# Halved first adapter up-product, ReLU and down-product at the start; halved sum and store of the final output tile at the end

A Trainium2 kernel in raw Bass, reviewed for correctness before it was run.

## The reference

~~~python
import numpy as np
import jax
import jax.numpy as jnp
def _softmax(x, axis=-1):
    return jax.nn.softmax(x, axis=axis)
def _gelu(x):
    return jax.nn.gelu(x, approximate=True)
def _silu(x):
    return jax.nn.silu(x)
def _sigmoid(x):
    return jax.nn.sigmoid(x)
def _layernorm(x, axis=-1, eps=1e-05):
    m = jnp.mean(x, axis=axis, keepdims=True)
    v = jnp.var(x, axis=axis, keepdims=True)
    return (x - m) / jnp.sqrt(v + eps)
def _scatter_add(tgt, idx, src, axis=0):
    return tgt.at[idx].add(src)
def _segment_sum(src, seg, n):
    return jax.ops.segment_sum(src, seg, n)
kernel_name = 'mk_cond_resid_d2_seqx_r2_c74ad0'
def setup_inputs(seed: int=0):
    np.random.seed(seed)
    _w = jnp.asarray
    def _rec_inputs():
        import jax
        import jax.numpy as jnp
        _rk = jax.random.key(seed)
        x = -7.109e-05 + 0.9999 * jax.random.normal(jax.random.fold_in(_rk, 1), (16, 512, 512), jnp.float32)
        _lenS = 512 - jax.random.randint(jax.random.fold_in(_rk, 7), (16,), 0, max(1, 512 // 4) + 1, jnp.int32)
        _lenS2 = 512 - jax.random.randint(jax.random.fold_in(_rk, 8), (16,), 0, max(1, 512 // 4) + 1, jnp.int32)
        itok_B_0_8 = jax.random.randint(jax.random.fold_in(_rk, 11), (16,), 0, 9, jnp.int32)
        itok_B_0_7 = jax.random.randint(jax.random.fold_in(_rk, 12), (16,), 0, 8, jnp.int32)
        return (x, itok_B_0_8, itok_B_0_7)
    x, itok_B_0_8, itok_B_0_7 = _rec_inputs()
    def _L0_cond_setup():
        import jax, jax.numpy as jnp
        import numpy as np
        LN_EPS = 1e-05
        key = jax.random.key(seed)
        ks = jax.random.split(key, 8)
        B, S, H, A, L = (32, 1024, 512, 128, 10)
        return {'hidden_states': jax.random.normal(ks[0], (B, S, H), dtype=jnp.float32), 'language_ids': jax.random.randint(ks[1], (B,), 0, L, dtype=jnp.int64), 'W1': jax.random.normal(ks[2], (L, H, A), dtype=jnp.float32) * (1.0 / np.sqrt(H)), 'b1': jnp.zeros((L, A), dtype=jnp.float32), 'W2': jax.random.normal(ks[3], (L, A, H), dtype=jnp.float32) * (1.0 / np.sqrt(A)), 'b2': jnp.zeros((L, H), dtype=jnp.float32), 'gamma': jnp.ones((L, H), dtype=jnp.float32), 'beta': jnp.zeros((L, H), dtype=jnp.float32)}
    _L0_cond_all = _L0_cond_setup()
    _L0_cond_in = {k: v for k, v in _L0_cond_all.items() if k in ('W1', 'b1', 'W2', 'b2', 'gamma', 'beta')}
    del _L0_cond_all
    def _L1_cond_setup():
        import jax, jax.numpy as jnp
        import numpy as np
        IN, HID, OUT, PART, E = (512, 2048, 512, 128, 8)
        B, N = (16, 1024)
        key = jax.random.key(seed)
        ks = jax.random.split(key, 8)
        s1 = 1.0 / np.sqrt(IN)
        s2 = 1.0 / np.sqrt(HID)
        return {'x': jax.random.normal(ks[0], (B, N, IN), dtype=jnp.float32), 'indices': jax.random.randint(ks[1], (B,), 0, E, dtype=jnp.int64), 'W1': jax.random.uniform(ks[2], (IN, HID), jnp.float32, -s1, s1), 'b1': jax.random.uniform(ks[3], (HID,), jnp.float32, -s1, s1), 'W2': jax.random.uniform(ks[4], (HID, OUT - PART), jnp.float32, -s2, s2), 'b2': jax.random.uniform(ks[5], (OUT - PART,), jnp.float32, -s2, s2), 'We': jax.random.uniform(ks[6], (E, HID, PART), jnp.float32, -s2, s2), 'be': jax.random.uniform(ks[7], (E, PART), jnp.float32, -s2, s2)}
    _L1_cond_all = _L1_cond_setup()
    _L1_cond_in = {k: v for k, v in _L1_cond_all.items() if k in ('W1', 'b1', 'W2', 'b2', 'We', 'be')}
    del _L1_cond_all
    return {'x': x, 'itok_B_0_8': itok_B_0_8, 'itok_B_0_7': itok_B_0_7, 'L0_cond_W1': _L0_cond_in['W1'], 'L0_cond_b1': _L0_cond_in['b1'], 'L0_cond_W2': _L0_cond_in['W2'], 'L0_cond_b2': _L0_cond_in['b2'], 'L0_cond_gamma': _L0_cond_in['gamma'], 'L0_cond_beta': _L0_cond_in['beta'], 'L1_cond_W1': _L1_cond_in['W1'], 'L1_cond_b1': _L1_cond_in['b1'], 'L1_cond_W2': _L1_cond_in['W2'], 'L1_cond_b2': _L1_cond_in['b2'], 'L1_cond_We': _L1_cond_in['We'], 'L1_cond_be': _L1_cond_in['be']}
def reference(x, itok_B_0_8, itok_B_0_7, L0_cond_W1, L0_cond_b1, L0_cond_W2, L0_cond_b2, L0_cond_gamma, L0_cond_beta, L1_cond_W1, L1_cond_b1, L1_cond_W2, L1_cond_b2, L1_cond_We, L1_cond_be):
    import jax
    import jax.numpy as jnp
    def _L0_cond_ref(hidden_states, language_ids, W1, b1, W2, b2, gamma, beta):
        import jax, jax.numpy as jnp
        import numpy as np
        LN_EPS = 1e-05
        w1 = W1[language_ids]
        w2 = W2[language_ids]
        h = jnp.einsum('bsh,bha->bsa', hidden_states, w1) + b1[language_ids][:, None, :]
        h = jax.nn.relu(h)
        adapted = jnp.einsum('bsa,bah->bsh', h, w2) + b2[language_ids][:, None, :]
        x = hidden_states + adapted
        mean = jnp.mean(x, axis=-1, keepdims=True)
        var = jnp.mean(jnp.square(x - mean), axis=-1, keepdims=True)
        normed = (x - mean) * jax.lax.rsqrt(var + LN_EPS)
        return normed * gamma[language_ids][:, None, :] + beta[language_ids][:, None, :]
    def _L1_cond_ref(x, indices, W1, b1, W2, b2, We, be):
        import jax, jax.numpy as jnp
        import numpy as np
        IN, HID, OUT, PART, E = (512, 2048, 512, 128, 8)
        B, N = (16, 1024)
        h = jax.nn.gelu(jnp.einsum('bni,ih->bnh', x, W1) + b1, approximate=False)
        shared_x = jnp.einsum('bnh,ho->bno', h, W2) + b2
        We_sel = We[indices]
        be_sel = be[indices]
        expert_x = jnp.einsum('bnh,bhp->bnp', h, We_sel) + be_sel[:, None, :]
        return jnp.concatenate([shared_x, expert_x], axis=-1)
    x = x + _L0_cond_ref(x, itok_B_0_8, L0_cond_W1, L0_cond_b1, L0_cond_W2, L0_cond_b2, L0_cond_gamma, L0_cond_beta)
    x = x + _L1_cond_ref(x, itok_B_0_7, L1_cond_W1, L1_cond_b1, L1_cond_W2, L1_cond_b2, L1_cond_We, L1_cond_be)
    return x
_drawn_inputs = setup_inputs
def setup_inputs(seed=0):
    import zlib
    import numpy as np
    out = dict(_drawn_inputs(seed))
    spreads = {'L0_cond_b1': (0.0, 0.1),
     'L0_cond_b2': (0.0, 0.1),
     'L0_cond_gamma': (1.0, 0.2),
     'L0_cond_beta': (0.0, 0.1)}
    factors = {'L1_cond_b1': 8.0, 'L1_cond_b2': 8.0, 'L1_cond_be': 8.0}
    for name, (base, spread) in spreads.items():
        noise = np.random.default_rng([zlib.crc32(name.encode()), seed]).standard_normal(out[name].shape)
        drawn = base * np.exp(spread * noise) if base else spread * noise
        out[name] = jnp.asarray(drawn.astype(out[name].dtype))
    for name, factor in factors.items():
        out[name] = (out[name] * factor).astype(out[name].dtype)
    return out
~~~

## The kernel before

This version passed the check below.

Parts that the change does not touch are left out, as marked.

~~~python
import numpy as np
import concourse.bass as bass
from concourse import mybir
P = 128
class Pair:
    def __init__(self, index):
        self.index = index
    def batch(self, b):
        return self.index * 2 + b
    def count(self, per_pair, extra):
        return self.index * per_pair + extra
    def front(self, per_pair, extra):
        return (self.index - 1) * per_pair + extra
def build(nc, xT, x, lang, expert, a_w1, a_b1, a_w2, a_b2, a_gamma, a_beta,
          m_w1, m_b1, m_w2, m_b2, m_we, m_be, out):
    f32, f32r = mybir.dt.float32, mybir.dt.float32r
    ALU, ACT = mybir.AluOpType, mybir.ActivationFunctionType
    EPS = 1e-5
    BATCHES, TOK, D = x.shape
    HID = m_b1.shape[0] * m_b1.shape[1]
    SHARED, PART = m_w2.shape[1], m_we.shape[-1]
    LANGS, EXPERTS = a_w1.shape[0], m_we.shape[0]
    PAIRS = BATCHES // 2
    KC = D // P
    TT = TOK // P
    HC = HID // P
    GROUPS = HC // 2
    WIDE = PART + SHARED + PART
# ... lines 29 to 43 left out
    HI, LO = 0, 1
# ... lines 45 to 83 left out
    w1_kept = nc.dram_tensor("w1_kept", [GROUPS, P, 2, 7, 2 * P], f32r, kind="Internal").ap()
    w2_kept = nc.dram_tensor("w2_kept", [GROUPS, P, 2, 2, SHARED], f32r, kind="Internal").ap()
    up_a, up_b, up_c = (nc.alloc_psum_tensor(f"up_{n}", [P, TOK], f32) for n in "abc")
    down = [nc.alloc_psum_tensor(f"down{t}", [P, D], f32) for t in range(TT)]
    aux = nc.alloc_psum_tensor("aux", [P, TOK], f32)
    def sem(name):
        return nc.alloc_semaphore(name)
    def sems(name, n):
        return [sem(f"{name}{j}") for j in range(n)]
    in_w1, in_w2, in_w1raw = sems("in_w1_", 2), sems("in_w2_", 2), sems("in_w1raw_", 2)
    kept_w1, kept_w2 = sems("kept_w1_", 2), sems("kept_w2_", 2)
    in_e = [sems(f"in_e{b}_", 2) for b in range(2)]
    in_xT = [sems(f"in_xT{b}_", KC) for b in range(2)]
    in_x = [sems(f"in_x{b}_", TT) for b in range(2)]
    in_aw = [sems(f"in_aw{b}_", 2) for b in range(2)]
    in_b1, in_vec, in_gamma, in_mb = (sems(n, 2) for n in ("in_b1_", "in_vec", "in_gamma", "in_mb"))
    in_const, in_first_aw = sem("in_const"), sem("in_first_aw")
    out_done = [sems(f"out_done{b}_", TT) for b in range(2)]
    pe_p = [None, *sems("pe_p", 8)[1:]]
    pe_h, pe_y = sems("pe_h", 2), sems("pe_y", 2)
    pe_a1, pe_a2 = sem("pe_a1"), sem("pe_a2")
    pe_tr = sems("pe_tr", 2)
    act_s1, act_gelu, act_ghi = sem("act_s1"), sem("act_gelu"), sems("act_ghi", 2)
    act_xhi, act_h0, act_h0hi = sem("act_xhi"), sem("act_h0"), sem("act_h0hi")
    act_b12, act_bhi, act_thi = sem("act_b12"), sem("act_bhi"), sem("act_thi")
    act_w1hi, act_w2hi = sem("act_w1hi"), sem("act_w2hi")
    dve_q, dve_u2, dve_c12, dve_c22, dve_c21 = (sem(n) for n in ("dve_q", "dve_u2", "dve_c12", "dve_c22", "dve_c21"))
    dve_glo = sems("dve_glo", 2)
    dve_xlo, dve_h0lo, b_low, dve_t = (sem(n) for n in ("dve_xlo", "dve_h0lo", "b_low", "dve_t"))
    pool_var = sem("pool_var")
    dve_u, dve_st, dve_mv, dve_var, dve_gm, dve_x1 = (
        sem(n) for n in ("dve_u", "dve_st", "dve_mv", "dve_var", "dve_gm", "dve_x1"))
    dve_out = sems("dve_out", 2)
    dve_w1, dve_w2 = sem("dve_w1"), sem("dve_w2")
    pool_c, pool_ident, aw_rounded, aw_split = sem("pool_c"), sem("pool_ident"), sem("aw_rounded"), sem("aw_split")
    pool_xb, pool_rstd, pool_res, pool_tlo = sem("pool_xb"), sem("pool_rstd"), sem("pool_res"), sem("pool_tlo")
    act_ready = sem("act_ready")
# ... lines 121 to 129 left out
    def raw(ap):
        return ap.bitcast(f32)
    def xT_tile(m, b, k):
        return (g[:, b, k % 2, k // 2], g_raw[:, b, k % 2, k // 2]) if m is first else (xTs[:, k % 2], xTs_raw[:, k % 2])
    def aw_tile(m, b, n):
        return (xTs[:, n], xTs_raw[:, n]) if m is first and b == 1 else (aw[:, n], aw_raw[:, n])
    def h0_tile(m, b):
        return (bo[:, T4, 1], bo_raw[:, T4, 1]) if m is first and b == 1 else (h0[:, :], h0_raw[:, :])
    def b21_raw(c):
# ... lines 139 to 152 left out
    def nth(i, k, tile):
        order = (C11, C21, C12, C22) if i is first and k == 0 else (C11, C12, C22, C21)
        return order.index(tile) + 1
    def group_done(eng, pr, b, k):
        if k % 2 == 0:
            eng.wait_ge(pe_h[b], pr.count(GROUPS // 2, k // 2 + 1))
        else:
            eng.wait_ge(pe_y[b], pr.count(2 * GROUPS, TT * (k // 2 + 1)))
    def slots_free(eng, i, b, k):
        if k >= 2:
# ... lines 163 to 165 left out
    ADAPTER_UP = {0: (0, 0), 1: (0, 2), 2: (1, 0), 3: (1, 2)}
    ADAPTER_DOWN = {2: (0, 0), 3: (0, 2), 4: (1, 0), 5: (1, 2)}
    ADAPTER_WEIGHTS = {0: (0, 0), 1: (0, 1), 2: (1, 0), 4: (1, 1)}
    FIRST_BANKS = down, (up_b, up_c, aux, down[0])
    FIRST_B11, FIRST_B21 = (down[3], down[1]), (down[2], down[1])
    FIRST_B12, FIRST_B22 = (down[3], up_b), (aux, down[0])
    FIRST_C = up_a, down[2], down[1], up_c
    WARMING = 12, 2, 0, 0
# ... lines 174 to 192 left out
    def first_lo(eng, tile, of_w, of_x, c, closes):
# ... lines 194 to 196 left out
        if closes:
            last.then_inc(pe_first, 1)
    def first_half(eng, tile, of_w, of_x, opens, closes):
        for c in range(2):
# ... lines 201 to 239 left out
    def pe_p1(eng, i, m, k):
# ... lines 241 to 254 left out
        else:
            up_product(eng, i, up_a, k, A11, B11, True, False).then_inc(pe_p[1], 1)
    def pe_p5(eng, i, m, k):
        if i is first and k == 1:
# ... lines 259 to 264 left out
        if m and k - 1 in ADAPTER_DOWN:
            b, t = ADAPTER_DOWN[k - 1]
            eng.wait_ge(dve_u, m.front(2 * TT, b * TT + t + 2))
        up_product(eng, i, up_c, k, S1, T1, True, False).then_inc(pe_p[5], 1)
    def wait_first_t(eng, of):
        eng.wait_ge(pool_tlo, t_order(first).index((of, 1)) + 1)
    def pe_p6(eng, i, m, k):
# ... lines 272 to 279 left out
        if i is not first or k > 0:
            eng.wait_ge(dve_c21, seven(i, k))
        up_product(eng, i, up_b, k, S2, T2, True, False).then_inc(pe_p[6], 1)
    def pe_p2(eng, i, k):
        eng.wait_ge(act_s1, seven(i, k + 1))
        up_product(eng, i, up_a, k, A12, B21, False, True).then_inc(pe_p[2], 1)
    def pe_p3(eng, i, k):
        eng.wait_ge(dve_q, seven(i, k + 1))
        up_product(eng, i, up_c, k, S4, B22, False, True).then_inc(pe_p[3], 1)
    def pe_p7(eng, i, k):
        eng.wait_ge(dve_u2, seven(i, k + 1))
# ... lines 291 to 293 left out
    def pe_p4(eng, i, k):
        eng.wait_ge(dve_c22, seven(i, k + 1))
        if i is first and k == 1:
            wait_first_t(eng, T4)
        up_product(eng, i, up_b, k, A22, T4, False, True).then_inc(pe_p[4], 1)
    def pe_down(eng, pr, b, k, halves=range(2)):
        opens, closes = k % 2 == 0, k % 2 == 1
        if pr is first:
            eng.wait_ge(dve_w2, k + 1)
        else:
            eng.wait_ge(dve_w2, GROUPS)
            eng.wait_ge(in_w2[k % 2], pr.count(8 * GROUPS, 16 * (k // 2 + 1)))
        eng.wait_ge(pool_e[b], pr.count(GROUPS, k + 1))
        cols = slice(b * PART, b * PART + D)
        for h in halves:
            eng.wait_ge(dve_glo[b], pr.count(2 * GROUPS, 2 * k + h + 1))
            for t in range(TT):
                if opens and h == 0:
                    if b == 1:
                        eng.wait_ge(dve_out[0], pr.count(4 * GROUPS, 2 * TT * (k // 2) + 2 * (t + 1)))
                    elif pr is first and k == 0:
                        eng.wait_ge(act_gelu, 4)
                        eng.wait_ge(act_b12, 2)
                        eng.wait_ge(dve_t, 6)
                    else:
                        eng.wait_ge(dve_out[1], pr.count(2 * GROUPS, TT * (k // 2 - 1) + t + 1))
                s = slice(t * P, (t + 1) * P)
                last = three_passes(eng, down[t][:, :], g[:, b, k % 2, h, HI, s], g[:, b, k % 2, h, LO, s],
                                    w2[:, k % 2, h, HI, cols], w2[:, k % 2, h, LO, cols],
                                    opens and h == 0, closes and h == 1)
                if closes and h == 1:
                    last.then_inc(pe_y[b], 1)
        if opens and 1 in halves:
            last.then_inc(pe_h[b], 1)
    def pe_adapter_up(eng, m, b, k, bank=aux):
        if k == 0:
            eng.wait_ge(aw_split, m.front(4, 2 * b + 1))
# ... lines 331 to 335 left out
            else:
                eng.wait_ge(act_h0, m.count(2, 1))
        eng.wait_ge(dve_xlo, m.front(2 * KC, b * KC + k + 1))
        tile, wt = xT_tile(m, b, k)[0], aw_tile(m, b, 0)[0]
        s = slice(k * P, (k + 1) * P)
        three_passes(eng, bank[:, :], wt[:, HI, s], wt[:, LO, s], tile[:, HI, :], tile[:, LO, :],
                     k == 0, k == KC - 1).then_inc(pe_a1, 1)
    def pe_adapter_down(eng, m, b, t, bank):
        if t == 0:
            eng.wait_ge(aw_split, m.front(4, 2 * b + 2))
            eng.wait_ge(dve_h0lo, m.front(2, b + 1))
        h, wt = h0_tile(m, b)[0], aw_tile(m, b, 1)[0]
        s = slice(t * P, (t + 1) * P)
        three_passes(eng, bank[:, :], h[:, HI, s], h[:, LO, s], wt[:, HI, :], wt[:, LO, :],
                     True, True).then_inc(pe_a2, 1)
    def pe_first_up_part(eng, b, bank, k):
        if k == 0:
            eng.wait_ge(in_aw[b][0], 16)
        if b == 0 and k == 2:
            eng.wait_ge(in_first_aw, 16)
        eng.wait_ge(in_xT[b][k], 16)
        eng.matmul(bank[:, :], aw_tile(first, b, 0)[1][:, LO, k * P:(k + 1) * P], xT_tile(first, b, k)[1][:, LO, :],
                   start=k == 0, stop=k == KC - 1, skip_group_check=True).then_inc(pe_a1, 1)
    def pe_first_up(eng, b, bank):
        for k in range(KC):
            pe_first_up_part(eng, b, bank, k)
    def pe_first_x_part(eng, b, t, k):
        bank = FIRST_BANKS[b][t]
        if b == 0:
            eng.wait_ge(in_xT[b][k], 16)
            source = xT_tile(first, b, k)[1][:, LO, :]
        else:
            eng.wait_ge(act_xb, k + 1)
            source = xb_tile(k)
        if b == 1 and k == 0 and t == 2:
            eng.wait_ge(act_h0, 1)
        if b == 1 and k == 0 and t == 3:
            eng.wait_ge(dve_x1, 1)
        last = eng.matmul(bank[:, k * P:(k + 1) * P], source[:, t * P:(t + 1) * P],
                          ident[:, :], is_transpose=True, start=k == 0, stop=k == KC - 1, skip_group_check=True)
        if b == 0 and k == KC - 1:
            last.then_inc(pe_x, 1)
    def pe_first_x(eng, t):
        for k in range(KC):
            pe_first_x_part(eng, 1, t, k)
    def pe_first_b2(eng, t):
        if t == 0:
            eng.wait_ge(act_ones, 1)
            eng.wait_ge(dve_b2lo, 1)
        eng.wait_ge(dve_first_beta, t + 1)
        eng.matmul(FIRST_BANKS[0][t][:, :], ones_row[0:B2_ROWS, :], b2_row[:, HI, :], start=False, stop=False,
                   skip_group_check=True)
    def pe_first_down(eng, b, t):
        s = slice(t * P, (t + 1) * P)
        if t == 0:
            eng.wait_ge(act_h0, b + 1)
            eng.wait_ge(in_aw[b][1], 16)
        eng.matmul(FIRST_BANKS[b][t][:, :], h0_tile(first, b)[1][:, LO, s], aw_tile(first, b, 1)[1][:, LO, :],
                   start=False, stop=True, skip_group_check=True).then_inc(pe_a2, 1)
    def pe_transpose(eng, m, b, c, bank=aux):
        for t in range(TT):
            last = eng.transpose(bank[:, t * P:(t + 1) * P], x1[:, b, t, c * P:(c + 1) * P], ident[:, :])
        last.then_inc(pe_tr[b], 1)
    def pe_first_transpose(eng, of, c, bank):
        for t in range(TT):
            col = (of == B21) * 2 * P + c * P
            last = eng.matmul(bank[:, t * P:(t + 1) * P], x1[:, 0, t, col:col + P], ident[:, :], is_transpose=True,
                              start=t == 0, stop=False, skip_group_check=True)
        last.then_inc(pe_tr[0], 1)
    def pe_first_low(eng, of, c, bank):
        n = b_count(first, of, c)
        eng.wait_ge(act_minus, 1)
        eng.wait_ge(act_kept, n)
        eng.wait_ge(act_bhi, n)
        eng.matmul(bank[:, :], minus[:, :], bo[:, of, c, HI, :], start=False, stop=True,
                   skip_group_check=True).then_inc(pe_lo, 1)
    def pe_first_b12(eng, t):
        eng.wait_ge(dve_x1, TT + t + 1)
        for c in range(2):
            last = eng.transpose(FIRST_B12[c][:, t * P:(t + 1) * P], x1[:, 1, t, c * P:(c + 1) * P], ident[:, :])
            if t == TT - 1:
                last.then_inc(pe_tr[1], 1)
    def pe_first_group(eng, i):
        for c in range(2):
# ... lines 420 to 434 left out
    def pe_step(eng, i, m, k):
# ... lines 436 to 446 left out
        if m and k == GROUPS - 1:
            eng.wait_ge(dve_x1, m.count(2 * TT, 2 * TT))
            eng.wait_ge(dve_c21, seven(i, k))
            pe_transpose(eng, m, 1, 0, up_b)
            eng.wait_ge(act_h0, m.count(2, 2))
            pe_transpose(eng, m, 0, 0)
        if k % 2 == 0:
# ... lines 454 to 518 left out
    def act_g(eng, i, k, tile):
# ... lines 520 to 533 left out
        j = k + h * GROUPS
        eng.activation(values, source, ACT.Gelu, bias=m_b1_sb[:, j:j + 1]).then_inc(act_gelu, 1)
        if i is not first or k > 0 or tile in (C12, C22):
            act_g_hi(eng, i, k, tile)
    def act_g_hi(eng, i, k, tile):
        b, h = ((0, 0), (1, 0), (1, 1), (0, 1))[tile]
        values = g_raw[:, b, k % 2, h, LO, :]
        eng.wait_ge(act_gelu, i.count(4 * GROUPS, 4 * k + nth(i, k, tile)))
        eng.copy(g[:, b, k % 2, h, HI, :], values).then_inc(act_ghi[b], 1)
    def act_xT_hi(eng, m, b, k):
        tile, values = xT_tile(m, b, k)
        eng.wait_ge(in_xT[b][k], m.count(16, 16))
        eng.copy(tile[:, HI, :], values[:, LO, :]).then_inc(act_xhi, 1)
    def act_relu(eng, m, b, bank=aux):
        tile, values = h0_tile(m, b)
        eng.wait_ge(pe_a1, m.count(2 * KC, (b + 1) * KC))
        eng.wait_ge(in_b1[b], m.count(16, 16))
        if m is not first:
            eng.wait_ge(pe_a2, m.count(2 * TT, b * TT))
            if b == 0:
                eng.wait_ge(dve_t, m.count(8, 0))
                eng.wait_ge(pool_tlo, m.count(8, 0))
        eng.activation(values[:, LO, :], bank[:, :], ACT.Relu, bias=a_b1_sb[:, b:b + 1]).then_inc(act_h0, 1)
        if m is first:
            return
        eng.wait_ge(act_h0, m.count(2, b + 1))
        eng.copy(tile[:, HI, :], values[:, LO, :]).then_inc(act_h0hi, 1)
    def act_aw_hi(eng, m, b, n):
        tile, values = aw_tile(m, b, n)
        eng.wait_ge(in_aw[b][n], m.count(16, 16))
        eng.copy(tile[:, HI, :], values[:, LO, :]).then_inc(aw_rounded, 1)
    def act_first_xb(eng, k):
        eng.wait_ge(in_xT[1][k], 16)
        eng.wait_ge(in_b2[1], 16 * KC)
        eng.activation(xb_tile(k), xT_tile(first, 1, k)[1][:, LO, :], ACT.Identity,
                       bias=b2_column[:, k:k + 1]).then_inc(act_xb, 1)
    def act_first_hi(eng, of, c, bank):
        eng.wait_ge(pe_tr[0], b_count(first, of, c))
        eng.copy(bo[:, of, c, HI, :], bank[:, :]).then_inc(act_bhi, 1)
    def act_first_keep(eng, of, c, bank):
        kept = t1[:, c, :] if of == B11 else b21_raw(c)
        eng.copy(kept, bank[:, :]).then_inc(act_kept, 1)
    def act_first_low(eng, of, c, bank):
# ... lines 577 to 581 left out
    def act_first_w_hi(eng, n):
        s = slice(n * A22, n * A22 + 2)
        eng.wait_ge(in_w1raw[0], 48)
        eng.copy(w1[:, 0, HI, s, :], w1_raw[:, 0, LO, s, :]).then_inc(act_first_w, 1)
    def act_b12_copy(eng, m, c, bank=aux):
        eng.wait_ge(pe_tr[1], m.count(KC, c + 1))
        if m is first:
            eng.wait_ge(dve_t, c + 1)
        eng.copy(b12[:, c, :], bank[:, :]).then_inc(act_b12, 1)
    def act_b11_hi(eng, m, c, bank=aux):
        eng.wait_ge(pe_tr[0], m.count(KC, c + 1))
        eng.wait_ge(pe_p[1], seven(m, 0))
        eng.copy(bo[:, B11, c, HI, :], bank[:, :]).then_inc(act_bhi, 1)
    def act_b22_hi(eng, m, c, bank=aux):
        eng.wait_ge(pe_tr[1], m.count(KC, 2 + c + 1))
        eng.wait_ge(pe_p[3], seven(m, 0))
        eng.copy(bo[:, B22, c, HI, :], bank[:, :]).then_inc(act_bhi, 1)
    def act_b21_hi(eng, m, c, bank=aux):
        eng.wait_ge(pe_tr[0], m.count(KC, 2 + c + 1))
        eng.wait_ge(pe_p[2], seven(m, 0))
        eng.copy(bo[:, B21, c, HI, :], bank[:, :]).then_inc(act_bhi, 1)
# ... lines 603 to 606 left out
    T_PRODUCT = {T1: 5, T2: 6, T3: 7, T4: 4}
# ... lines 608 to 619 left out
    def act_expert_hi(eng, b, k):
        hi, lo, values = expert_tiles(b, k)
        eng.wait_ge(in_e[b][k % 2], 16)
        eng.copy(hi, values).then_inc(act_eh[b], 1)
    def act_second_step(eng, i, m):
        act_first_sum(eng, i, 1)
# ... lines 626 to 706 left out
    def dve_sum_q(eng, i, k):
        eng.wait_ge(pe_p[5], seven(i, k + 1))
        eng.wait_ge(act_s1, seven(i, k + 1))
        if i is not first or k > 1:
            eng.wait_ge(act_gelu, i.count(4 * GROUPS, 4 * (k - 1) + nth(i, k - 1, C22)))
        eng.tensor_tensor(q[:, :], up_c[:, :], s1[:, :], ALU.add).then_inc(dve_q, 1)
    def dve_sum_u2(eng, i, k):
        eng.wait_ge(pe_p[6], seven(i, k + 1))
        if i is first:
            eng.wait_ge(act_s1, seven(i, k + 1))
        if i is not first or k > 1:
            eng.wait_ge(act_gelu, i.count(4 * GROUPS, 4 * (k - 1) + nth(i, k - 1, C12)))
        eng.tensor_tensor(u2[:, :], up_b[:, :], s1[:, :], ALU.add).then_inc(dve_u2, 1)
    def dve_sum_c12(eng, i, k):
        eng.wait_ge(pe_p[3], seven(i, k + 1))
        eng.wait_ge(dve_u2, seven(i, k + 1))
        eng.tensor_tensor(u2[:, :], up_c[:, :], u2[:, :], ALU.add).then_inc(dve_c12, 1)
    def dve_sum_c22(eng, i, k):
        eng.wait_ge(pe_p[7], seven(i, k + 1))
        eng.wait_ge(dve_q, seven(i, k + 1))
        eng.tensor_tensor(q[:, :], up_b[:, :], q[:, :], ALU.add).then_inc(dve_c22, 1)
    def dve_sum_c21(eng, i, k):
        eng.wait_ge(pe_p[4], seven(i, k + 1))
        slots_free(eng, i, 0, k)
        eng.tensor_tensor(g_raw[:, 0, k % 2, 1, LO, :], up_b[:, :], s1[:, :], ALU.add).then_inc(dve_c21, 1)
    def dve_g_lo(eng, i, k, tile):
        b, h = ((0, 0), (1, 0), (1, 1), (0, 1))[tile]
        eng.wait_ge(act_ghi[b], i.count(2 * GROUPS, 2 * k + h + 1))
        eng.tensor_tensor(g[:, b, k % 2, h, LO, :], g_raw[:, b, k % 2, h, LO, :],
                          raw(g[:, b, k % 2, h, HI, :]), ALU.subtract).then_inc(dve_glo[b], 1)
    def dve_down_sum(eng, pr, b, k, tiles=range(TT)):
        for t in tiles:
            eng.wait_ge(pe_y[b], pr.count(2 * GROUPS, TT * (k // 2) + t + 1))
            if k == 1:
                eng.wait_ge(pool_res, pr.count(2 * TT, b * TT + t + 1))
            if b == 0:
                if k > 1:
                    eng.wait_ge(dve_out[0], pr.count(4 * GROUPS, 2 * TT * (k // 2 - 1) + 2 * (t + 1)))
                eng.tensor_tensor(resid[:, 0, t, SHARED:D], down[t][:, 0:PART], resid[:, 0, t, SHARED:D],
                                  ALU.add).then_inc(dve_out[0], 1)
                eng.tensor_tensor(resid[:, 0, t, 0:SHARED], down[t][:, PART:D], resid[:, 0, t, 0:SHARED],
                                  ALU.add).then_inc(dve_out[0], 1)
            else:
                if k > 1:
                    eng.wait_ge(dve_out[1], pr.count(2 * GROUPS, TT * (k // 2 - 1) + t + 1))
                eng.tensor_tensor(resid[:, 1, t, :], down[t][:, :], resid[:, 1, t, :],
                                  ALU.add).then_inc(dve_out[1], 1)
    def dve_xT_lo(eng, m, b, k):
        tile, values = xT_tile(m, b, k)
        eng.wait_ge(act_xhi, m.front(2 * KC, b * KC + k + 1))
        eng.tensor_tensor(tile[:, LO, :], values[:, LO, :], raw(tile[:, HI, :]), ALU.subtract).then_inc(dve_xlo, 1)
    def dve_h0_lo(eng, m, b):
        tile, values = h0_tile(m, b)
        eng.wait_ge(act_h0hi, m.front(2, b + 1))
        eng.tensor_tensor(tile[:, LO, :], values[:, LO, :], raw(tile[:, HI, :]), ALU.subtract).then_inc(dve_h0lo, 1)
    def dve_add_adapter(eng, m, b, t, bank):
        n = b * TT + t + 1
        eng.wait_ge(pe_a2, m.count(2 * TT, n))
        eng.wait_ge(pool_xb, m.front(4 * TT, 2 * n))
        eng.tensor_tensor(x1[:, b, t, :], bank[:, :], x1[:, b, t, :], ALU.add).then_inc(dve_u, 1)
    def dve_moments(eng, m, b, t):
        n = b * TT + t + 1
# ... lines 769 to 773 left out
        eng.wait_ge(dve_mv, m.count(2 * TT, n))
        eng.tensor_scalar(var_eps[:, n - 1:n], mean_var[:, b, t, 1:2], EPS, None, ALU.add).then_inc(dve_var, 1)
        if t == 0:
            eng.wait_ge(in_gamma[b], m.count(16, 16))
# ... lines 778 to 784 left out
    def dve_first_x_beta(eng, t):
# ... lines 786 to 788 left out
        eng.tensor_tensor(x1[:, 0, t, :], FIRST_BANKS[0][t][:, :], vec_tile(first, 0, BETA),
                          ALU.add).then_inc(dve_first_beta, 1)
    def dve_first_moments(eng, b, t, bank):
        n = b * TT + t + 1
# ... lines 793 to 802 left out
    def dve_first_finish(eng, b, t, bank):
# ... lines 804 to 810 left out
        eng.scalar_tensor_tensor(out=x1[:, b, t, :], in0=bank[:, :], scalar=rstd[:, n - 1:n],
                                 in1=x1[:, b, t, :], op0=ALU.mult, op1=ALU.add).then_inc(dve_x1, 1)
    def dve_finish(eng, m, b, t):
        n = b * TT + t + 1
        eng.wait_ge(pool_rstd, m.count(2 * TT, n))
        eng.wait_ge(dve_gm, m.count(2 * TT, n))
        eng.scalar_tensor_tensor(out=x1[:, b, t, :], in0=x1[:, b, t, :], scalar=rstd[:, n - 1:n],
                                 in1=xs[:, t, :], op0=ALU.mult, op1=ALU.add).then_inc(dve_x1, 1)
    def dve_finishes(eng, m, k):
        if m and k - 1 in ADAPTER_DOWN:
            b, t = ADAPTER_DOWN[k - 1]
            dve_finish(eng, m, b, t)
            dve_finish(eng, m, b, t + 1)
    def dve_b_lo(eng, m, of, c, bank=aux):
        eng.wait_ge(act_bhi, b_count(m, of, c))
        eng.tensor_tensor(bo[:, of, c, LO, :], bank[:, :], raw(bo[:, of, c, HI, :]),
                          ALU.subtract).then_inc(b_low, 1)
    def dve_t1(eng, m, c, bank=aux):
        eng.wait_ge(act_b12, m.count(2, c + 1))
        eng.wait_ge(pool_tlo, m.count(8, 0))
# ... lines 831 to 844 left out
    def dve_rest_w1_lo(eng):
        eng.wait_ge(act_w1hi, GROUPS)
        eng.tensor_tensor(w1[:, 0, LO, A22:7, :], w1_raw[:, 0, LO, A22:7, :], raw(w1[:, 0, HI, A22:7, :]),
                          ALU.subtract).then_inc(dve_w1, 1)
    def dve_t3(eng, m, c, bank=aux):
        eng.wait_ge(act_bhi, b_count(m, B22, c))
        if m is first:
            eng.wait_ge(act_b12, c + 1)
        eng.wait_ge(pe_p[7], seven(m, 0))
        eng.tensor_tensor(bo_raw[:, T3, c, LO, :], bank[:, :], b12[:, c, :], ALU.subtract).then_inc(dve_t, 1)
    def dve_t2(eng, m, c, bank=aux):
        eng.wait_ge(act_bhi, b_count(m, B22, c))
        eng.wait_ge(pe_a2, m.count(2 * TT, 2 * TT))
        eng.wait_ge(dve_t, m.count(8, c + 1))
        eng.tensor_tensor(t2_raw(c), bank[:, :], t1[:, c, :], ALU.subtract).then_inc(dve_t, 1)
    def dve_t3_t2(eng, m, c, bank=aux):
        dve_t3(eng, m, c, bank)
        dve_t2(eng, m, c, bank)
    def dve_t4(eng, m, c, bank=aux):
        eng.wait_ge(act_bhi, b_count(m, B21, c))
        eng.wait_ge(pe_p[4], seven(m, 0))
# ... lines 866 to 875 left out
    def dve_aw_lo(eng, m, b, n):
        tile, values = aw_tile(m, b, n)
        eng.wait_ge(aw_rounded, m.front(4, 2 * b + n + 1))
        eng.wait_ge(aw_split, m.front(4, 2 * b + n))
        eng.tensor_tensor(tile[:, LO, :], values[:, LO, :], raw(tile[:, HI, :]), ALU.subtract).then_inc(aw_split, 1)
    def dve_second_step(eng, i, m):
        dve_sum_q(eng, i, 1)
# ... lines 883 to 1112 left out
    def pool_weight_sums(eng, k, parts=range(4)):
        w = w1_raw[:, k % 2, LO]
        eng.wait_ge(in_w1raw[k % 2], 48 * (k // 2 + 1))
        if 0 in parts:
            eng.tensor_tensor(w[:, S1, :], a21[:, k % 2, :], w[:, A22, :], ALU.add).then_inc(pool_s, 1)
        if 1 in parts:
            eng.tensor_tensor(w[:, S3, :], w[:, A11, :], a21[:, k % 2, :], ALU.subtract).then_inc(pool_s, 1)
# ... lines 1120 to 1226 left out
    def load_xT(eng, m, b, k):
        if m is not first:
            eng.wait_ge(pe_a1, m.count(2 * KC, b * KC + k // 2 * 2))
        eng.dma_start(xT_tile(m, b, k)[1][:, LO, :], xT[m.batch(b), k, :, :]).then_inc(in_xT[b][k], 16)
    def load_aw(eng, m, b, n, language):
        if m is not first:
            if n == 0:
                eng.wait_ge(pe_a1, m.count(2 * KC, b * KC))
            else:
                eng.wait_ge(pe_a2, m.count(2 * TT, b * TT))
        src = a_w1 if n == 0 else a_w2
        eng.dma_start(aw_tile(m, b, n)[1][:, LO, :], src[language, :, :]).then_inc(in_aw[b][n], 16)
    def load_first_aw(eng, language):
        halves = slice(0, D // 2), slice(D // 2, D)
        for s, landed in zip(halves, (in_aw[0][0], in_first_aw)):
            eng.dma_start(aw_tile(first, 0, 0)[1][:, LO, s], a_w1[language, :, s]).then_inc(landed, 16)
    def load_b1(eng, m, b, language):
        if m is not first:
            eng.wait_ge(act_h0, m.count(2, b - 1))
        eng.dma_start(a_b1_sb[:, b:b + 1], a_b1[language, :, :]).then_inc(in_b1[b], 16)
    def load_biases(eng, m, b, language):
        if m is pairs[1] and b == 0:
# ... lines 1249 to 1269 left out
    def load_x(eng, m, b, ts=range(TT)):
        for t in ts:
            if m is not first:
                eng.wait_ge(dve_x1, m.count(2 * TT, (b - 1) * TT + t + 1))
            eng.dma_start(xs[:, t, :], x[m.batch(b), t * P:(t + 1) * P, :]).then_inc(in_x[b][t], 16)
    def load_expert_bias(eng, m, b, expert_id):
        eng.wait_ge(pool_res, m.count(2 * TT, 0))
# ... lines 1277 to 1304 left out
            group_done(eng, first, 1, k - 2)
        eng.dma_start(w2_raw[:, k % 2, :, LO, PART:D], m_w2_groups[k, :, :, :]).then_inc(in_w2[k % 2], 16)
    def keep_w2(eng, k):
        eng.wait_ge(dve_w2, k + 1)
        eng.dma_start(raw(w2_kept[k, :, :, :, :]), raw(w2[:, k % 2, :, :, PART:D])).then_inc(kept_w2[k % 2], 16)
    def load_w2(eng, i, k):
        eng.wait_ge(kept_w2[k % 2], 8 * GROUPS)
        slots_free(eng, i, 0, k)
        slots_free(eng, i, 1, k)
        eng.dma_start(raw(w2[:, k % 2, :, :, PART:D]), raw(w2_kept[k, :, :, :, :])).then_inc(in_w2[k % 2], 16)
    def load_experts(eng, k, experts):
        for b in range(2):
            cols = slice(0, PART) if b == 0 else slice(D, WIDE)
            eng.dma_start(w2_raw[:, k % 2, :, LO, cols],
                          m_we_groups[experts[b], k // 2, k % 2, :, :, :]).then_inc(in_e[b][k % 2], 16)
    def store(eng, i, b):
        for t in range(TT):
            if b == 0:
                eng.wait_ge(dve_out[0], i.count(4 * GROUPS, 3 * GROUPS + 2 * (t + 1)))
            else:
                eng.wait_ge(dve_out[1], i.count(2 * GROUPS, 3 * GROUPS // 2 + t + 1))
            eng.dma_start(out[i.batch(b), t * P:(t + 1) * P, :], resid[:, b, t, :]).then_inc(out_done[b][t], 16)
    def language_of(eng, m, b):
        return eng.value_load(lang[0:1, m.batch(b):m.batch(b) + 1], min_val=0, max_val=LANGS - 1)
    def expert_ids(eng, i):
        return [eng.value_load(expert[0:1, i.batch(b):i.batch(b) + 1], min_val=0, max_val=EXPERTS - 1) for b in range(2)]
    def sp_early(eng, m, language):
        load_xT(eng, m, 0, 0)
        load_xT(eng, m, 0, 1)
        load_aw(eng, m, 0, 0, language)
    def sp_pair(eng, i, m, after, ids):
        experts, language_a = ids
        if m:
# ... lines 1338 to 1340 left out
        for k in range(GROUPS):
            if i is first:
                if k == 0:
                    eng.wait_ge(pe_a1, 2 * KC)
                    eng.wait_ge(pe_a2, 2 * TT)
                    sp_early(eng, m, language_a)
# ... lines 1347 to 1415 left out
    with nc.Block() as block:
        @block.sync
        def _(eng):
# ... lines 1419 to 1432 left out
            experts = expert_ids(eng, first)
            load_experts(eng, 0, experts)
            load_w2_raw(eng, 1)
            load_experts(eng, 1, experts)
            for b in range(2):
                eng.dma_start(m_bias[:, b, 0:SHARED], m_b2.to_broadcast([P, SHARED])).then_inc(in_mb[b], 16)
                load_expert_bias(eng, first, b, experts[b])
            ids = experts, language_of(eng, pairs[1], 0)
            for n, i in enumerate(pairs):
                ids = sp_pair(eng, i, pairs[n + 1] if n + 1 < PAIRS else None,
                              pairs[n + 2] if n + 2 < PAIRS else None, ids)
            for b in range(2):
                store(eng, last_pair, b)
            for b in range(2):
                for t in range(TT):
                    eng.wait_ge(out_done[b][t], 16 * PAIRS)
        @block.tensor
        def _(eng):
            eng.wait_ge(pool_ident, 1)
            for k in range(KC):
                for _ in range(WARMING[k]):
                    eng.transpose(up_c[:, 0:P], ident[:, :], ident[:, :])
                for t in range(TT):
                    pe_first_x_part(eng, 0, t, k)
            pe_first_up(eng, 0, aux)
            pe_first_b2(eng, 0)
            pe_first_b2(eng, 1)
            for t in range(TT):
                pe_first_down(eng, 0, t)
                if t + 2 < TT:
                    pe_first_b2(eng, t + 2)
            pe_first_up(eng, 1, up_a)
            pe_first_x(eng, 0)
            pe_first_x(eng, 1)
            pe_first_down(eng, 1, 0)
            pe_first_down(eng, 1, 1)
            pe_first_x(eng, 2)
            pe_first_x(eng, 3)
            eng.wait_ge(dve_x1, TT)
            for c in range(2):
                pe_first_transpose(eng, B11, c, FIRST_B11[c])
            pe_first_transpose(eng, B21, 0, FIRST_B21[0])
            pe_first_down(eng, 1, 2)
            pe_first_down(eng, 1, 3)
            eng.wait_ge(pool_w1, 2)
            for c in range(2):
# ... lines 1479 to 1507 left out
            run(eng, pe_step)
            pe_down(eng, last_pair, 0, GROUPS - 1)
            pe_down(eng, last_pair, 1, GROUPS - 2)
            pe_down(eng, last_pair, 1, GROUPS - 1)
        @block.scalar
        def _(eng):
            for k in range(KC):
                load_xT(eng, first, 0, k)
            eng.wait_ge(pool_c, 4)
            eng.activation(act_spare[:, :], minus_half[:, :], ACT.Gelu).then_inc(act_ready, 1)
            eng.copy(ones_row[:, :], ones_row_raw[:, :]).then_inc(act_ones, 1)
            language = language_of(eng, first, 1)
            load_aw(eng, first, 1, 0, language)
            load_b2_column(eng, language)
            load_b1(eng, first, 1, language)
            act_relu(eng, first, 0)
            load_aw(eng, first, 1, 1, language)
            load_first_beta(eng, 1, language)
            load_gamma(eng, first, 1, language)
            eng.wait_ge(pool_minus, 1)
            eng.copy(minus[:, :], minus_raw[:, :]).then_inc(act_minus, 1)
            for k in range(KC):
                act_first_xb(eng, k)
            act_first_w_hi(eng, 0)
            act_first_w_hi(eng, 1)
            act_relu(eng, first, 1, up_a)
            act_w2_hi(eng, 0)
            for c in range(2):
                act_first_hi(eng, B11, c, FIRST_B11[c])
            for c in range(2):
                act_first_keep(eng, B11, c, FIRST_B11[c])
# ... lines 1539 to 1552 left out
                act_t_hi(eng, first, T1, c)
                act_b12_copy(eng, first, c, FIRST_B12[c])
            act_w1_hi(eng, 1)
            for c in range(2):
                act_t_hi(eng, first, T2, c)
            eng.wait_ge(in_const, 16)
            act_g(eng, first, 0, C11)
            act_g(eng, first, 0, C21)
            for c in range(2):
                act_xT_hi(eng, pairs[1], 0, c)
            act_aw_hi(eng, pairs[1], 0, 0)
            for c in range(2):
                act_t_hi(eng, first, T3, c)
            run(eng, act_step)
            act_g(eng, last_pair, GROUPS - 1, C21)
        @block.vector
        def _(eng):
            for t in range(TT):
                dve_first_x_beta(eng, t)
                if t == 0:
                    dve_b2_lo(eng)
            for t in range(TT):
                dve_first_moments(eng, 0, t, FIRST_BANKS[0][t])
                if t > 0:
                    dve_first_finish(eng, 0, t - 1, FIRST_BANKS[0][t - 1])
            dve_first_finish(eng, 0, 3, FIRST_BANKS[0][3])
            for t in range(TT):
                dve_first_moments(eng, 1, t, FIRST_BANKS[1][t])
                if t > 0:
                    dve_first_finish(eng, 1, t - 1, FIRST_BANKS[1][t - 1])
            dve_first_finish(eng, 1, 3, FIRST_BANKS[1][3])
# ... lines 1584 to 1631 left out
def kernel(x, itok_B_0_8, itok_B_0_7, L0_cond_W1, L0_cond_b1, L0_cond_W2, L0_cond_b2,
# ... lines 1633 to 1636 left out
    B, S, D = x.shape
    L, _, A = L0_cond_W1.shape
    HID = L1_cond_W1.shape[1]
    E, _, PART = L1_cond_We.shape
    KC, HC = D // P, HID // P
# ... lines 1642 to 1661 left out
    args = [nc.dram_tensor(n, a.shape, mybir.dt.from_np(a.dtype), kind="ExternalInput").ap()
            for n, a in arrays.items()]
    out = nc.dram_tensor("out", (B, S, D), mybir.dt.float32, kind="ExternalOutput").ap()
# ... lines 1665 to 1667 left out
~~~

## The change

The change shortens the head and the tail of the kernel. At the head, the first batch's adapter up-product is computed in two 256-token halves, so that ScalarE can apply ReLU to the first half while TensorE computes the second and the down-product can start earlier. At the tail, the last 128-token tile of the last batch is summed in two column halves. ScalarE's DMA queue stores the first half while VectorE adds the second, and the sync queue stores the rest.

~~~diff
--- before.py
+++ after.py
@@ -101,8 +101,9 @@
     out_done = [sems(f"out_done{b}_", TT) for b in range(2)]
     pe_p = [None, *sems("pe_p", 8)[1:]]
     pe_h, pe_y = sems("pe_h", 2), sems("pe_y", 2)
     pe_a1, pe_a2 = sem("pe_a1"), sem("pe_a2")
+    pe_first_half, act_first_half = sem("pe_first_half"), sem("act_first_half")
     pe_tr = sems("pe_tr", 2)
     act_s1, act_gelu, act_ghi = sem("act_s1"), sem("act_gelu"), sems("act_ghi", 2)
     act_xhi, act_h0, act_h0hi = sem("act_xhi"), sem("act_h0"), sem("act_h0hi")
     act_b12, act_bhi, act_thi = sem("act_b12"), sem("act_bhi"), sem("act_thi")
@@ -358,8 +359,26 @@
                    start=k == 0, stop=k == KC - 1, skip_group_check=True).then_inc(pe_a1, 1)
     def pe_first_up(eng, b, bank):
         for k in range(KC):
             pe_first_up_part(eng, b, bank, k)
+    def pe_first_up_halves(eng):
+        half = TOK // 2
+        for n in range(2):
+            for k in range(KC):
+                if n == 0 and k == 0:
+                    eng.wait_ge(in_aw[0][0], 16)
+                if n == 0 and k == 2:
+                    eng.wait_ge(in_first_aw, 16)
+                if n == 0:
+                    eng.wait_ge(in_xT[0][k], 16)
+                s = slice(n * half, (n + 1) * half)
+                last = eng.matmul(aux[:, s], aw_tile(first, 0, 0)[1][:, LO, k * P:(k + 1) * P],
+                                  xT_tile(first, 0, k)[1][:, LO, s], start=k == 0, stop=k == KC - 1,
+                                  skip_group_check=True)
+                if n == 1:
+                    last.then_inc(pe_a1, 1)
+                elif k == KC - 1:
+                    last.then_inc(pe_first_half, 1)
     def pe_first_x_part(eng, b, t, k):
         bank = FIRST_BANKS[b][t]
         if b == 0:
             eng.wait_ge(in_xT[b][k], 16)
@@ -387,10 +406,13 @@
                    skip_group_check=True)
     def pe_first_down(eng, b, t):
         s = slice(t * P, (t + 1) * P)
         if t == 0:
+            eng.wait_ge(in_aw[b][1], 16)
+        if b == 0 and t == 0:
+            eng.wait_ge(act_first_half, 1)
+        elif t == 2 * (1 - b):
             eng.wait_ge(act_h0, b + 1)
-            eng.wait_ge(in_aw[b][1], 16)
         eng.matmul(FIRST_BANKS[b][t][:, :], h0_tile(first, b)[1][:, LO, s], aw_tile(first, b, 1)[1][:, LO, :],
                    start=False, stop=True, skip_group_check=True).then_inc(pe_a2, 1)
     def pe_transpose(eng, m, b, c, bank=aux):
         for t in range(TT):
@@ -557,8 +579,17 @@
         if m is first:
             return
         eng.wait_ge(act_h0, m.count(2, b + 1))
         eng.copy(tile[:, HI, :], values[:, LO, :]).then_inc(act_h0hi, 1)
+    def act_first_relu(eng):
+        values, half = h0_tile(first, 0)[1], TOK // 2
+        eng.wait_ge(in_b1[0], 16)
+        eng.wait_ge(pe_first_half, 1)
+        eng.activation(values[:, LO, 0:half], aux[:, 0:half], ACT.Relu,
+                       bias=a_b1_sb[:, 0:1]).then_inc(act_first_half, 1)
+        eng.wait_ge(pe_a1, KC)
+        eng.activation(values[:, LO, half:TOK], aux[:, half:TOK], ACT.Relu,
+                       bias=a_b1_sb[:, 0:1]).then_inc(act_h0, 1)
     def act_aw_hi(eng, m, b, n):
         tile, values = aw_tile(m, b, n)
         eng.wait_ge(in_aw[b][n], m.count(16, 16))
         eng.copy(tile[:, HI, :], values[:, LO, :]).then_inc(aw_rounded, 1)
@@ -745,8 +776,13 @@
                 eng.tensor_tensor(resid[:, 0, t, SHARED:D], down[t][:, 0:PART], resid[:, 0, t, SHARED:D],
                                   ALU.add).then_inc(dve_out[0], 1)
                 eng.tensor_tensor(resid[:, 0, t, 0:SHARED], down[t][:, PART:D], resid[:, 0, t, 0:SHARED],
                                   ALU.add).then_inc(dve_out[0], 1)
+            elif pr is last_pair and k == GROUPS - 1 and t == TT - 1:
+                eng.wait_ge(dve_out[1], pr.count(2 * GROUPS, TT * (k // 2 - 1) + t + 1))
+                for s in (slice(0, D // 2), slice(D // 2, D)):
+                    eng.tensor_tensor(resid[:, 1, t, s], down[t][:, s], resid[:, 1, t, s],
+                                      ALU.add).then_inc(dve_out[1], 1)
             else:
                 if k > 1:
                     eng.wait_ge(dve_out[1], pr.count(2 * GROUPS, TT * (k // 2 - 1) + t + 1))
                 eng.tensor_tensor(resid[:, 1, t, :], down[t][:, :], resid[:, 1, t, :],
@@ -1316,10 +1352,17 @@
         for b in range(2):
             cols = slice(0, PART) if b == 0 else slice(D, WIDE)
             eng.dma_start(w2_raw[:, k % 2, :, LO, cols],
                           m_we_groups[experts[b], k // 2, k % 2, :, :, :]).then_inc(in_e[b][k % 2], 16)
+    def store_last_tile(eng, n):
+        s, t = slice(n * D // 2, (n + 1) * D // 2), TT - 1
+        eng.wait_ge(dve_out[1], last_pair.count(2 * GROUPS, 2 * GROUPS + n))
+        eng.dma_start(out[last_pair.batch(1), t * P:(t + 1) * P, s], resid[:, 1, t, s]).then_inc(out_done[1][t], 16)
     def store(eng, i, b):
         for t in range(TT):
+            if i is last_pair and b == 1 and t == TT - 1:
+                store_last_tile(eng, 1)
+                return
             if b == 0:
                 eng.wait_ge(dve_out[0], i.count(4 * GROUPS, 3 * GROUPS + 2 * (t + 1)))
             else:
                 eng.wait_ge(dve_out[1], i.count(2 * GROUPS, 3 * GROUPS // 2 + t + 1))
@@ -1444,24 +1487,23 @@
             for b in range(2):
                 store(eng, last_pair, b)
             for b in range(2):
                 for t in range(TT):
-                    eng.wait_ge(out_done[b][t], 16 * PAIRS)
+                    eng.wait_ge(out_done[b][t], 16 * PAIRS + (16 if (b, t) == (1, TT - 1) else 0))
         @block.tensor
         def _(eng):
             eng.wait_ge(pool_ident, 1)
             for k in range(KC):
                 for _ in range(WARMING[k]):
                     eng.transpose(up_c[:, 0:P], ident[:, :], ident[:, :])
                 for t in range(TT):
                     pe_first_x_part(eng, 0, t, k)
-            pe_first_up(eng, 0, aux)
-            pe_first_b2(eng, 0)
-            pe_first_b2(eng, 1)
-            for t in range(TT):
-                pe_first_down(eng, 0, t)
-                if t + 2 < TT:
-                    pe_first_b2(eng, t + 2)
+            pe_first_up_halves(eng)
+            for n in (0, 2):
+                pe_first_b2(eng, n)
+                pe_first_b2(eng, n + 1)
+                pe_first_down(eng, 0, n)
+                pe_first_down(eng, 0, n + 1)
             pe_first_up(eng, 1, up_a)
             pe_first_x(eng, 0)
             pe_first_x(eng, 1)
             pe_first_down(eng, 1, 0)
@@ -1519,9 +1561,9 @@
             language = language_of(eng, first, 1)
             load_aw(eng, first, 1, 0, language)
             load_b2_column(eng, language)
             load_b1(eng, first, 1, language)
-            act_relu(eng, first, 0)
+            act_first_relu(eng)
             load_aw(eng, first, 1, 1, language)
             load_first_beta(eng, 1, language)
             load_gamma(eng, first, 1, language)
             eng.wait_ge(pool_minus, 1)
@@ -1564,8 +1606,9 @@
             for c in range(2):
                 act_t_hi(eng, first, T3, c)
             run(eng, act_step)
             act_g(eng, last_pair, GROUPS - 1, C21)
+            store_last_tile(eng, 0)
         @block.vector
         def _(eng):
             for t in range(TT):
                 dve_first_x_beta(eng, t)
~~~

## The check

The check is the build for the chip, then a run in the instruction-level simulator with its race detector on. The run must end, and the outputs must be finite and agree with the reference within bounds. The ways it can end:

A. it passes
B. a data race: two accesses to the same memory (SBUF, PSUM or DRAM) that nothing orders, a PSUM bank conflict among them
C. a semaphore race: a wait that different increments can meet, or an increment or clear that is not ordered with a wait and can change what the wait sees
D. deadlock or hang: instructions wait on each other for ever, whether the build finds the cycle, the simulator stops, or the run times out
E. NaN or inf turns up in an output or on the way
F. wrong values: finite, but they differ from the reference by more than the check allows
G. a read of memory that was never written or still holds another tile's data, or an access out of bounds
H. the build refuses the kernel: no space, an operand or instruction that the hardware rules do not allow, or a check of the builder such as low-precision accumulation
I. the chip stops the program with an error

## The review, before the run

**Bank `aux` at the head (least trusted).** `aux` is `[P, TOK]` f32. With TOK = 512 that is 2 KiB per partition, exactly one PSUM bank.

`pe_first_up_halves` writes `aux[:, 0:256]` for k = 0..3, and the last of these matmuls increments `pe_first_half`. TensorE then goes straight on to `aux[:, 256:512]` with no wait at all, because every wait in that loop is under `n == 0`. Meanwhile `act_first_relu` passes `eng.wait_ge(pe_first_half, 1)` and reads `aux[:, 0:half]`. Nothing orders this read with the four matmuls of n = 1. The first wait by TensorE on `act_first_half` is in `pe_first_down(0, 0)`, after all of them.

The bytes are disjoint, but both engines are in the same bank and in all four quadrants. The Trainium skill's page "PSUM — Partial Sum Buffer" says that a TensorE write and a ScalarE read of one bank and quadrant at the same time collide, even at disjoint columns, and that the reader mostly gets wrong data.

The overlap is built in. By the skill's ScalarE timings, the 256-column activation takes roughly 0.4 µs or more. It starts just as the four N = 256 matmuls of n = 1 start. Overlapping the two is the purpose of the split.

The old `act_relu` waited for `pe_a1` at KC, so TensorE had left the bank. Elsewhere the visible code hands over whole banks. `act_b12_copy` even waits for `dve_t` on the first pair, apparently keeping two readers of one bank apart. The doubt is only whether the detector works by bank or by bytes.

**Accumulation bits.** The `start` of n = 1, k = 0 clears the written bits of the whole bank, but the first half is complete by then and its data stays. The later n = 1 matmuls add only to columns 256:512. Safe.

**Counts at the head.** `pe_a1` gets 4 increments, all from n = 1, so `wait_ge(pe_a1, KC)` and later totals hold. For b = 0, `pe_first_down` waits for `act_first_half` at t = 0 and `act_h0` ≥ 1 at t = 2. Tiles 0 and 1 read h0 columns 0:256, and tiles 2 and 3 read 256:512. For b = 1, `t == 2 * (1 - b)` is t = 0 with `act_h0` ≥ 2, as before.

**Reuse of `aux`.** `pe_first_x_part(1, 2, 0)` waits for `act_h0` ≥ 1. Together with the earlier wait on `act_first_half` this covers both activations.

**Order of `pe_first_b2`.** Each bank still gets its b2 row before its closing down matmul, and each row waits for `dve_first_beta`. Safe.

**Tail sums.** GROUPS = 8, so `dve_out[1]` stands at 112 when the last pair's own sums begin. Its k = 7 tiles 0 to 2 reach 125, 126 and 127. The two halves of tile 3 give 128 and 129. `store_last_tile` waits for 128 + n, which matches. The wait before the halves is 112 + 12 = 124, the same as in the old branch.

**Tail stores.** ScalarE stores columns 0:256 and sync stores 256:512. VectorE's second sum writes only the second half while the first is being stored. `store` returns after `store_last_tile(eng, 1)`, so nothing is stored twice.

**`out_done[1][3]`.** It gets 8·16 + 16 = 144, and the final wait is 144. Two queues increment it without mutual order, but only the full sum meets that wait.

**Deadlock.** ScalarE's store comes after its last `act_g`, so nothing VectorE needs lies behind it. At the head, `in_b1[0]` was waited for before too. No cycle was found.

**Numerics and build.** The products, dtypes and accumulation order are unchanged. Two extra semaphores and 256-column operands should be legal.

Chances: A 28%, B 60%, C 4%, D 2%, E 1%, F 2%, G 1%, H 1%, I 1%.

Forecast: B

## The result

The version failed with a data race.

~~~text
PsumBankConflict: PSUM bank conflict (core 0): Activation READ(aux) and the earlier PE WRITE(aux) both use PSUM bank 7, partitions 0-31, and nothing orders them: the earlier instruction is PE instruction #38 and engine Activation is only synchronized with PE instructions through #34. Two engines may not access one 2048-byte PSUM bank within the same 32-partition quadrant at the same time, reads included and whether or not their bytes overlap (here partitions 0-127 on PE and 0-127 on Activation): the bank is one single-ported RAM per partition and the hardware does not arbitrate. On trn2 the NEFF runs to completion and NRT reports TRAINIUM_NC_ERROR_TYPE_PSUM_COLLISION (NRT_EXEC_COMPLETED_WITH_ERR, code 1004), a colliding read can return corrupted data and a colliding Activation or DVE write is mostly dropped; measured for every pairing of a PE write, an Activation read or write and a DVE read or write in one block, clean across quadrants and across banks. Order the two with a semaphore wait, or put them on different banks. (neuron-cc's scheduler fences such pairs, in a pass concourse does not run; Tile serializes the accesses to each PSUM bank.)
Prior Instruction I-2333 :  PE Matmult out=[dt.float32@aux_set+256:[[512, 128], [1, 256]]] in=[dt.float32@g_raw_56_set+3840:[[8192, 128], [1, 256]], dt.float32@aw_raw_60_set+896:[[2048, 128], [1, 128]]] start_tensor_calc=False stop_tensor_calc=True tile_size=(128, 128) tile_position=(0, 0)  update:S[pe_a1]++1
Current Instruction I-10810 : ACT Activation wait:S[pe_first_half]>=1 out=[dt.float32@h0_raw_62_set+512:[[1024, 128], [1, 256]]] in=[dt.float32@aux_set:[[512, 128], [1, 256]], dt.float32@a_b1_sb_80_set:[[2, 128], [1, 1]], 1, 0] func=ActivationFunctionType.Relu  update:S[act_first_half]++1
~~~

## The repair

A later version passed the same check. Against the failing version:

~~~diff
--- before.py
+++ after.py
@@ -365,19 +365,19 @@
         for n in range(2):
             for k in range(KC):
                 if n == 0 and k == 0:
                     eng.wait_ge(in_aw[0][0], 16)
                 if n == 0 and k == 2:
                     eng.wait_ge(in_first_aw, 16)
                 if n == 0:
                     eng.wait_ge(in_xT[0][k], 16)
                 s = slice(n * half, (n + 1) * half)
-                last = eng.matmul(aux[:, s], aw_tile(first, 0, 0)[1][:, LO, k * P:(k + 1) * P],
+                last = eng.matmul((up_b, aux)[n][:, s], aw_tile(first, 0, 0)[1][:, LO, k * P:(k + 1) * P],
                                   xT_tile(first, 0, k)[1][:, LO, s], start=k == 0, stop=k == KC - 1,
                                   skip_group_check=True)
                 if n == 1:
                     last.then_inc(pe_a1, 1)
                 elif k == KC - 1:
                     last.then_inc(pe_first_half, 1)
     def pe_first_x_part(eng, b, t, k):
         bank = FIRST_BANKS[b][t]
         if b == 0:
@@ -578,19 +578,19 @@
         eng.activation(values[:, LO, :], bank[:, :], ACT.Relu, bias=a_b1_sb[:, b:b + 1]).then_inc(act_h0, 1)
         if m is first:
             return
         eng.wait_ge(act_h0, m.count(2, b + 1))
         eng.copy(tile[:, HI, :], values[:, LO, :]).then_inc(act_h0hi, 1)
     def act_first_relu(eng):
         values, half = h0_tile(first, 0)[1], TOK // 2
         eng.wait_ge(in_b1[0], 16)
         eng.wait_ge(pe_first_half, 1)
-        eng.activation(values[:, LO, 0:half], aux[:, 0:half], ACT.Relu,
+        eng.activation(values[:, LO, 0:half], up_b[:, 0:half], ACT.Relu,
                        bias=a_b1_sb[:, 0:1]).then_inc(act_first_half, 1)
         eng.wait_ge(pe_a1, KC)
         eng.activation(values[:, LO, half:TOK], aux[:, half:TOK], ACT.Relu,
                        bias=a_b1_sb[:, 0:1]).then_inc(act_h0, 1)
     def act_aw_hi(eng, m, b, n):
         tile, values = aw_tile(m, b, n)
         eng.wait_ge(in_aw[b][n], m.count(16, 16))
         eng.copy(tile[:, HI, :], values[:, LO, :]).then_inc(aw_rounded, 1)
     def act_first_xb(eng, k):
~~~

## Which parts matter

Each of these was run through the same check:

- only the part of the repair at lines 374 to 374 (from `last = eng.matmul(aux[:, s], aw_tile(first, 0, 0)[1][:, LO, k * P:(k +`) of the failing version: failed with a data race, as before
- only the part of the repair at lines 587 to 587 (from `eng.activation(values[:, LO, 0:half], aux[:, 0:half], ACT.Relu,`) of the failing version: read memory that it had not written, or went out of bounds ("RuntimeError: Attempt to read data for psum tensor up_b (id: 2) accessed memory that's uninitialized")

## Why

**The fault.** `aux` is one `[P, TOK]` f32 PSUM tensor. At TOK = 512 that is 2048 bytes per partition, a single bank, which the message calls bank 7. The change splits its columns between two engines that run at the same time.

`pe_first_up_halves` issues four matmuls into `aux[:, 0:256]`. The last of them carries `last.then_inc(pe_first_half, 1)`. TensorE then goes straight on to four matmuls into `aux[:, 256:512]`. Every wait in that loop stands under `if n == 0`, so nothing holds the n = 1 matmuls back.

On ScalarE, `act_first_relu` passes `eng.wait_ge(pe_first_half, 1)` and reads `aux[:, 0:half]`. Its wait on `pe_a1` comes only after that activation. TensorE's first wait on `act_first_half` is in `pe_first_down(0, 0)`, behind all eight matmuls. No semaphore therefore orders the read with the n = 1 writes in either direction.

**The numbers in the message.** Before the new function, TensorE issues 12 + 2 warming transposes and 4 × 4 matmuls from `pe_first_x_part`, which makes 30. The n = 0 matmuls are then #31 to #34 and the n = 1 matmuls #35 to #38.

`pe_first_half` sits on #34, hence "only synchronized with PE instructions through #34". #38 is n = 1, k = 3: it has `stop_tensor_calc=True`, its output starts at `aux_set+256`, and it increments `pe_a1`. The current instruction carries `wait:S[pe_first_half]>=1`, so it is the first of the two activations.

The bytes are disjoint: columns 0 to 255 are read and 256 to 511 are written. The rule goes by bank and 32-partition quadrant, as the message states, and both accesses cover partitions 0 to 127. The version before was ordered because `act_relu` waited until `pe_a1` showed all KC matmuls done.

**The repair.** Two lines move the first half to another bank. The matmul writes `(up_b, aux)[n][:, s]`, and the first activation reads `up_b[:, 0:half]`. ScalarE now reads `up_b` while TensorE writes `aux`, and the intended overlap is kept. The second activation reads `aux` only after `eng.wait_ge(pe_a1, KC)`. This is a cure: the two engines no longer use one bank at the same time here.

The runs of parts show that both lines are needed. With only the matmul line, the activation still reads `aux` while n = 1 writes it, and the check reports the data race as before. With only the activation line, `up_b` is read before anything has written it, and the run stops on uninitialised memory.

`up_b` is free at that point. The visible code before it writes only `up_c` and the `down` banks. Its next visible writer is `pe_first_x(eng, 0)`, which TensorE reaches after `pe_first_down(0, 0)` has waited on `act_first_half`.

**What has nothing to do with it.** The repair leaves the tail as it was: the split `dve_out[1]` sums, `store_last_tile` and the raised `out_done` wait. It also leaves the regrouped `pe_first_b2` and `pe_first_down` calls. The repaired version passes with all of them.

**Not settled.** A wait for `pe_a1` at KC before the first activation should also remove the race, but would give up the overlap; not run. How long the two accesses overlap in time is not shown. Nor is it shown whether the failing version's values would have been wrong, because the check stopped first.

## On a chip

Very likely harmful on a chip: the skill's PSUM page reports that a TensorE write and a ScalarE read of one bank and quadrant collide even at disjoint columns, giving status 1004 and mostly wrong data for the reader, which here could corrupt the first half of h0. That the two really overlap rests on the code, which issues the n = 1 matmuls with no wait after the increment that releases the read; no hardware run is shown.

## The review in hindsight

The forecast was right, and for the cause the message names. The deciding step was to ask which TensorE instruction releases ScalarE and what TensorE does next: "TensorE then goes straight on to `aux[:, 256:512]` with no wait at all, because every wait in that loop is under `n == 0`". The review had already sized `aux` as exactly one bank, so the disjoint columns did not count as protection.

It left one doubt open, "whether the detector works by bank or by bytes". The message settles that: the rule holds "whether or not their bytes overlap".

The tail arithmetic (124, then 128 and 129, and 144 for the last `out_done`) fits the passing run of the repaired version, which keeps those lines. No real flaw shows in the argument.

## What to carry to other kernels

When a PSUM result is split into column halves so that one engine can drain the first half while TensorE fills the second, compute the bank of each half. Two column halves of one 2048-byte bank in the same 32-partition quadrants need either different banks or a wait that keeps the engines apart, because disjoint bytes are not enough. When a half moves to another bank, move producer and consumer together: here, moving only the write left the race, and moving only the read gave an uninitialised read.
